# A change to a kernel

A Trainium2 kernel in raw Bass. Each change is traced through the code before it is run; then its result is given, and at the end why.

## The inputs

From the reference program:

~~~python
kernel_name = 'mk_adj_resnorm_d4_adj_64_e7ca5b'
~~~

The reference program's inputs, by name, type and shape:

~~~text
x: float32 [8192, 64]
adj: float32 [8192, 8192]
L0_gnn_t: float32 [1]
L0_gnn_B: float32 [64, 64]
L0_gnn_W1: float32 [65, 256]
L0_gnn_b1: float32 [256]
L0_gnn_W2: float32 [256, 64]
L0_gnn_b2: float32 [64]
L1_gnn_weights: float32 [4, 64, 64]
L1_gnn_bias: float32 [64]
L2_gnn_W: float32 [128, 64]
L2_gnn_b: float32 [64]
L3_gnn_weight: float32 [64, 64]
L3_gnn_bias: float32 [64]
~~~

## The kernel

This version passes the check below. Parts that the changes do not touch are left out, as marked.

~~~python
import math
from collections import namedtuple
import concourse.bass as bass
from concourse import mybir
from concourse.alu_op_type import AluOpType as ALU
Pair = namedtuple("Pair", "c k r kind I J pr opens closes first_of_block")
def block_of(k, r, NB):
    return NB - 1 - r if k % 2 else r
def sweep_groups(k, NB):
    blocks = [block_of(k, r, NB) for r in range(NB)]
    out = []
    if k == 1:
        for r in range(NB):
            single, older = ("S", r, blocks[r:]), ("P", r, blocks[:r])
# ... lines 15 to 17 left out
        order = "D2 D1 D0 D3 D4 P1 D5 P2 D6 P3 D7 P4 P5 P6 P7"
    else:
        order = "D2 D1 D0 D3 D4 P1 D5 P2 P3 D6 P4 D7 P5 P6 P7"
    for name in order.split():
        r = int(name[1:])
# ... lines 23 to 29 stand in the diff
    P = 128
    D = x_cols.shape[0]
    N = x_cols.shape[1]
    BLK = 1024
    NB = N // BLK
    G = N // P
    Q = BLK // P
    NP = 4
    NR = 6
    NH = 3
    NW = 4
    HALF = 512
    HID = w1.shape[1]
# ... lines 43 to 50 left out
    def place(name, shape, dt, at_byte=None):
        size = 2 if dt == bf16 else 4
        for n in shape[1:]:
            size *= n
        off = (at_off[0] + 31) // 32 * 32 if at_byte is None else at_byte
        if at_byte is None:
            at_off[0] = off + size
        return nc.alloc_sbuf_tensor_at(name, shape, dt, offset=off), off
    T, T_at = place("T", [P, G, 2, 2, D], f32r)
    SV, SV_at = place("SV", [P, N], f32)
    O, _ = place("O", [P, G, D], f32)
    raw, raw_at = place("raw", [P, NR, 2, BLK], f32)
    lo, _ = place("lo", [P, NR, 2, BLK], f32r, raw_at)
    hi, _ = place("hi", [P, NH, 2, BLK], f32r)
# ... lines 65 to 79 stand in the diff
    hb_sb, _ = place("hb_sb", [P, 3, HC], f32)
    eye, _ = place("eye", [P, P], f32)
    pick1, _ = place("pick1", [P, D + 1], f32)
    comb2, _ = place("comb2", [P, 2 * D], f32)
# ... lines 84 to 93 stand in the diff
    RD, _ = place("RD", [P, G], f32)
    st1, _ = place("st1", [P, Q], f32)
    st2, _ = place("st2", [P, Q], f32)
    st3, _ = place("st3", [P, Q], f32)
    w_bias, _ = place("w_bias", [P, 1], f32)
    spare, _ = place("spare", [P, 1], f32)
    S, _ = place("S", [P, G, 2 * D], f32r, SV_at)
    block_bytes = Q * 4 * D * 4
    M, _ = place("M", [P, Q, BLK], bf16, T_at + 6 * block_bytes)
    Wf, _ = place("Wf", [P, NW, BLK], f32r, T_at + 4 * block_bytes)
    assert at_off[0] <= nc.sbuf_usable_end, (at_off, nc.sbuf_usable_end)
    sem = nc.alloc_semaphore
    raw_in = [sem(f"raw_in{s}") for s in range(NR)]
    hi_done, lo_done = sem("hi_done"), sem("lo_done")
    hi_used, pair_done = sem("hi_used"), sem("pair_done")
    sv_act, sv_dve = sem("sv_act"), sem("sv_dve")
    ut_act, ut_dve = sem("ut_act"), sem("ut_dve")
    comb_done, psf_free = sem("comb_done"), sem("psf_free")
    h_done, tanh_done = sem("h_done"), sem("tanh_done")
    x_done, tp_done, tt_done, w_done = sem("x_done"), sem("tp_done"), sem("tt_done"), sem("w_done")
    xo_done, tpx_done, tx_done = sem("xo_done"), sem("tpx_done"), sem("tx_done")
    var_ready, sd_ready = sem("var_ready"), sem("sd_ready")
# ... lines 116 to 122 stand in the diff
    pool_ready, const_ready = sem("pool_ready"), sem("const_ready")
    half = [sem(f"half{h}") for h in range(2)]
    rank_done, wt_done, weigh_done = sem("rank_done"), sem("wt_done"), sem("weigh_done")
    ot_done, rows_done, rows_used = sem("ot_done"), sem("rows_done"), sem("rows_used")
    out_ready, out_all = sem("out_ready"), sem("out_all")
    ACC = [nc.alloc_psum_tensor(f"ACC{a}", [P, BLK], f32) for a in range(2)]
    PSF = nc.alloc_psum_tensor("PSF", [P, Q, P], f32)
    PST = nc.alloc_psum_tensor("PST", [P, BLK], f32)[:]
    PSF_flat = PSF[:].rearrange("p q n -> p (q n)")
    def ph(slot):
        return slice(D * slot, D * slot + D)
    def u_slot(k):
        return (k - 1) % 2
    def cols(I):
        return slice(I * BLK, (I + 1) * BLK)
    def gs(I):
        return slice(I * Q, (I + 1) * Q)
    pairs, acc_of, group_end, row_end, group_order = [], {}, {}, {}, []
# ... lines 141 to 151 stand in the diff
                                      J == blocks[0] and pr == 0, J == blocks[-1] and pr == NP - 1, pr == 0))
            group_order.append((k, kind, r))
            group_end[k, kind, r] = row_end[k, r] = pairs[-1].c
    n_pairs = len(pairs)
    last_use = {(p.k, p.J): p.c for p in pairs}
    n_all = n_pairs + NB * NB * NP
    n_chunks = NB * G
    last_acc = acc_of[group_order[-1]]
    row_no = {}
    for k, kind, r in group_order:
        if group_end[k, kind, r] == row_end[k, r]:
            row_no[k, r] = len(row_no)
    v_count = {(k, block_of(k, r, NB)): n + 1 for (k, r), n in row_no.items()}
    at_c = {name: {} for name in ("PE", "DVE", "ACT")}
# ... lines 166 to 171 stand in the diff
        c = row_end[1, r] - 16
        due("PE", c, "hid0", 1, r)
        due("ACT", c + 3, "tanh0", 1, r)
        due("PE", c + 3, "hid1", 1, r)
        due("ACT", c + 6, "tanh1", 1, r)
    for k, kind, r in group_order:
        c = group_end[k, kind, r]
        if k > 1 and kind == "D":
            due("ACT", c - NP + (2 if r == 0 else 0), "st", k, r)
# ... lines 181 to 196 stand in the diff
            due("ACT", c + 9, "root", k, r)
            due("DVE", c + 8, "fin_b", k, r)
            due("PE", c + 10, "tp", k, r)
            due("ACT", c + 13, "tt", k, r)
            due("PE", c + 13, "w02", k, r)
            due("DVE", c + 15, "res", k, r)
        elif k < 5:
            if k == 3:
                due("DVE", c, "whole", k, r)
            if r:
                due("DVE", c + 2, "sum", k, r)
                due("ACT", c + 5, "keep", k, r)
            due("PE", c + 2, "comb", k, r)
            due("DVE", c + 5, "fin_a", k, r)
            if k == 4:
                due("ACT", c + 8, "root", k, r)
                due("DVE", c + 7, "fin_b", k, r)
        elif r < NB - 1:
            due("DVE", c - 3, "whole", k, r)
            due("PE", c - 2, "tpx", k, r)
            due("ACT", c + 1, "tx", k, r)
            if r:
                due("DVE", c + 2, "sum", k, r)
            due("PE", c + 2, "comb", k, r)
            due("DVE", c + 5, "fin_a", k, r)
            due("ACT", c + 7, "root", k, r)
            due("DVE", c + 7, "fin_b", k, r)
            due("ACT", c + 10, "root", k, r)
# ... lines 225 to 233 stand in the diff
            due("ACT", c, "tx", k, r)
            due("DVE", c + 1, "sum", k, r)
            due("PE", c + 3, "comb", k, r)
            due("DVE", c + 7, "fin_a", k, r)
            due("ACT", c + 5, "root", k, r)
            due("DVE", c + 10, "fin_b", k, r)
            due("ACT", c + 8, "root", k, r)
            due("DVE", c + 13, "fin_c", k, r)
            due("PE", c + 11, "tp", k, r)
            due("ACT", c + 12, "tt", k, r)
            due("PE", c + 13, "l3w", k, r)
            due("ACT", c + 14, "s_hi", k, r)
            due("DVE", c + 18, "s_lo", k, r)
    for I in range(NB - 1):
        c = n_pairs + (I + 1) * NP * NB - 1
        due("ACT", c + 2, "ot", 6, I)
        due("PE", c + 4, "rows", 6, I)
        due("DVE", c + 8, "out_a", 6, I)
        due("DVE", c + 9, "out_b", 6, I)
        due("DVE", c + 10, "out_c", 6, I)
        due("DVE", c + 11, "out_d", 6, I)
    def steps(engine, c):
        return at_c[engine].get(c, ())
    def numbered(engine, *names):
        count = {}
        for c in sorted(at_c[engine]):
            for step, k, r in at_c[engine][c]:
# ... lines 261 to 272 stand in the diff
    psf_got = numbered("DVE", "fin_a", "res", "s_lo")
    assert [key[1:] for key in psf_put] == [key[1:] for key in psf_got]
# ... lines 275 to 289 stand in the diff
    held_before, holder = {}, {}
# ... lines 291 to 304 stand in the diff
                    I, o = divmod(c - n_pairs, NB * NP)
                    J, pr = divmod(NB * NP - 1 - o, NP)
                s, before = c % NR, c - NR
                if 0 <= before < n_pairs:
                    sp.wait_ge(pair_done, before + 1)
                elif before >= n_pairs:
                    sp.wait_ge(half[0], 2 * (before - n_pairs) + 2)
                    sp.wait_ge(half[1], 2 * (before - n_pairs) + 2)
                sp.dma_start(raw[:, s], at[(I * NB + J) * NP + pr].rearrange(
                    "p (s i) -> p s i", s=2)).then_inc(raw_in[s], 16)
        @block.gpsimd
        def _(pool):
            for n, src in enumerate((w1_t, b1_c, t_col)):
                pool.dma_start(hb_sb[:, n, :], src).then_inc(c_hid, 16)
            for lo_p in (0, D):
                pool.dma_start(l1w_sb[lo_p:lo_p + D], l1_w).then_inc(c_rest, 16)
                pool.dma_start(l2wb[lo_p:lo_p + D], l2_w[:, D:2 * D]).then_inc(c_rest, 16)
# ... lines 322 to 335 stand in the diff
                nc.gpsimd.memset(T[:, g, 0, 1].bitcast(f32), 1.0)
                nc.gpsimd.memset(T[:, g, 1, 1].bitcast(f32), 0.0).then_inc(pool_ready, 1)
        @block.scalar
        def _(act):
            roots = [0]
            def split_hi(c):
                act.wait_ge(raw_in[c % NR], 16 * (c // NR + 1))
# ... lines 343 to 345 left out
                nc.scalar.copy(hi[:, c % NH], raw[:, c % NR]).then_inc(hi_done, 1)
            def weights(m):
# ... lines 348 to 350 left out
                nc.scalar.activation(Wf[:, m % NW, :], rank_banks[m % 2], ACT.Exp, scale=-LN2,
                                     bias=w_bias[:, 0:1]).then_inc(wt_done, 1)
# ... lines 353 to 356 left out
            def evacuate_out(I):
                act.wait_ge(weigh_done, (I + 1) * G)
                nc.scalar.copy(OT[:], out_acc[I % 2]).then_inc(ot_done, 1)
            def step(what, k, r):
                I, u, v = block_of(k, r, NB), ph(u_slot(k)), ph(1 - u_slot(k))
                if what == "diag":
                    part = v if r < NB - 1 else slice(0, P)
                    act.wait_ge(pair_done, group_end[k, "D", r] + 1)
                    nc.scalar.copy(SV[part, cols(I)], ACC[acc_of[k, "D", r]][part, :]).then_inc(sv_act, 1)
                elif what == "st":
                    act.wait_ge(v_done, v_count[k - 1, I])
                    if k == 3:
                        act.wait_ge(pair_done, d_end[d_turn[k, r] - 2] + 1)
                        src, dst = T[:, gs(I), :, u_slot(k)], ST[d_turn[k, r] % 2][:]
                    else:
# ... lines 372 to 392 stand in the diff
                    else:
                        act.wait_ge(comb_done, combs["comb", k, r])
                    nc.scalar.copy(SV[v, cols(I)], ACC[acc_of[k, "P", r]][v, :]).then_inc(sv_act, 1)
                elif what in ("tanh0", "tanh1"):
                    c = int(what[-1])
                    if c == 0:
                        act.wait_ge(const_ready, 1)
                        if r:
                            act.wait_ge(res_done, r)
                    act.wait_ge(h_done, 2 * r + c + 1)
                    nc.scalar.activation(hT[:, c, :], PST, ACT.Tanh, bias=hb_sb[:, 0, c:c + 1]).then_inc(
                        tanh_done, 1)
                elif what == "root":
                    root()
                elif what == "tt":
                    act.wait_ge(tp_done, tps["tp", k, r])
                    src = PSF_flat if (k, r) == (5, NB - 1) else PST
                    nc.scalar.copy(TT[:], src[0:D, :]).then_inc(tt_done, 1)
                elif what == "tx":
                    act.wait_ge(tpx_done, r + 1)
                    nc.scalar.copy(TX[:], PST[0:D, :]).then_inc(tx_done, 1)
                elif what == "s_hi":
                    act.wait_ge(w_done, NB + r + 1)
                    nc.scalar.activation(S[:, gs(I), 0:D], PSF[:, :, 0:D], ACT.Copy, scale=SCALE).then_inc(
# ... lines 417 to 427 stand in the diff
                else:
                    weights(2 * (c - n_pairs))
                    weights(2 * (c - n_pairs) + 1)
                for args in steps("ACT", c):
# ... lines 432 to 435 left out
            nc.scalar.activation(RD[:], RS[:], ACT.Sqrt).then_inc(sd_ready, 1)
            for I in range(NB):
                act.wait_ge(out_ready, I + 1)
                act.dma_start(out[I], O[:, gs(I), :]).then_inc(out_all, 16)
            act.wait_ge(out_all, 16 * NB)
        @block.vector
        def _(dve):
            links, roots = [0], [0]
            tt, ts = nc.vector.tensor_tensor, nc.vector.tensor_scalar
            stt, copy = nc.vector.scalar_tensor_tensor, nc.vector.tensor_copy
            a0, a1 = ph(0), ph(1)
            def link(ins):
                links[0] += 1
                ins.then_inc(dve_chain, 1)
                dve.wait_ge(dve_chain, links[0])
            def over_feats(col):
                return col.unsqueeze(2).broadcast_to([P, Q, D])
            def over_rows(row):
                return row.unsqueeze(1).broadcast_to([P, Q, D])
            def first_operand(b):
                g = gs(block_of(1, b, NB))
                dve.wait_ge(c_x[b], 16)
                link(copy(T[:, g, 0, 0], O[:, g]))
                tt(T[:, g, 1, 0], O[:, g], T[:, g, 0, 0].bitcast(f32), ALU.subtract).then_inc(t_init, 1)
                dve.wait_ge(c_bias, 16)
                dve.wait_ge(t_init, b + 1)
# ... lines 462 to 477 stand in the diff
                nc.vector.memset(w_bias[:], -LN2 * (127 - CUT + MARK))
                ts(comb4[:], l1w_sb[:, 3, :], 2.0, None, ALU.mult).then_inc(const_ready, 1)
# ... lines 480 to 498 stand in the diff
                if m % 2 == 0:
                    dve.wait_ge(raw_in[c % NR], 16 * (c // NR + 1))
                if m >= Q - 1:
                    dve.wait_ge(rank_done, m - Q + 2)
                for h in range(2):
                    part = slice(h * HALF, (h + 1) * HALF)
                    src = raw[:, c % NR, 1 - m % 2, part]
                    if m % G == 0:
                        ins = ts(M[:, (m + 1) % Q, part], src, 0.0, None, ALU.not_equal)
                    else:
                        dve.wait_ge(half[h], m)
                        ins = stt(M[:, (m + 1) % Q, part], src, 0.0, M[:, m % Q, part], ALU.not_equal, ALU.add)
                    ins.then_inc(half[h], 1)
            def row_sums():
                link(nc.vector.tensor_reduce(st1[:], xr[:], AX, ALU.add))
            def centre():
                row_sums()
                link(stt(xr[:], over_feats(st1[:]), -1.0 / D, xr[:], ALU.mult, ALU.add))
                link(tt(sq[:], xr[:], xr[:], ALU.mult))
                link(nc.vector.tensor_reduce(st1[:], sq[:], AX, ALU.add))
                ts(st1[:], st1[:], 1.0 / D, EPS, ALU.mult, ALU.add).then_inc(var_ready, 1)
            def rooted():
                roots[0] += 1
                dve.wait_ge(sd_ready, roots[0])
            def scale():
                rooted()
                link(nc.vector.reciprocal(st3[:], st2[:]))
# ... lines 526 to 531 stand in the diff
                g, f0, f1 = gs(I), PSF[:, :, 0:D], PSF[:, :, D:2 * D]
                dve.wait_ge(comb_done, combs["comb", k, r])
                if k == 1:
                    link(copy(RS[:, g], PSF[:, :, D]))
                    link(tt(sq[:], PST[:, 0:Q * D].rearrange("p (q d) -> p q d", q=Q), over_feats(RS[:, g]),
                            ALU.mult))
                    tt(xr[:], f0, sq[:], ALU.subtract).then_inc(psf_free, 1)
                    dve.wait_ge(psf_free, psf_put["comb", k, r])
                    link(tt(xr[:], xr[:], O[:, g, :], ALU.add))
                    centre()
                elif k == 2:
                    write_v(k, I, f0).then_inc(v_done, 1)
                    tt(O[:, g, :], O[:, g, :], f1, ALU.add).then_inc(psf_free, 1)
                elif k == 3:
                    link(tt(xr[:], f0, xo[:], ALU.subtract))
                    write_v(k, I, xr[:]).then_inc(v_done, 1)
                    tt(O[:, g, :], O[:, g, :], f1, ALU.add).then_inc(psf_free, 1)
                elif k == 4:
                    tt(xr[:], f0, O[:, g, :], ALU.add).then_inc(psf_free, 1)
                    dve.wait_ge(psf_free, psf_put["comb", k, r])
                    centre()
                else:
                    link(tt(sq[:], f1, over_feats(RD[:, g]), ALU.mult))
                    if r:
# ... lines 556 to 562 stand in the diff
                if k == 5:
                    rooted()
                    link(ts(st3[:], st2[:], L2_EPS, None, ALU.max))
                    link(nc.vector.reciprocal(st3[:], st3[:]))
                    link(stt(xr[:], xr[:], 0.0, over_feats(st3[:]), ALU.max, ALU.mult))
                    link(tt(xr[:], xr[:], xo[:], ALU.add))
                    centre()
                else:
                    ins = scale()
                    if k == 1:
                        ins.then_inc(x_done, 1)
                        dve.wait_ge(x_done, block_of(1, I, NB) + 1)
                    else:
                        link(ins)
                    write_v(k, I, xr[:]).then_inc(v_done, 1)
            def step(what, k, r):
                I, u = block_of(k, r, NB), ph(u_slot(k))
                g = gs(I)
                if what == "consts":
# ... lines 582 to 592 stand in the diff
                    tt(SV[u, cols(I)], SV[u, cols(I)], ACC[acc_of[k, "D", r]][u, :], ALU.add).then_inc(sv_dve, 1)
                elif what == "sum":
                    part = u if k < 5 else slice(0, P)
                    dve.wait_ge(pair_done, group_end[k, "P", r] + 1)
                    dve.wait_ge(sv_act, act_sv["diag", k, r])
                    if r < NB - 1:
                        dve.wait_ge(sv_dve, dve_sv["diag", k, r])
                    tt(SV[part, cols(I)], SV[part, cols(I)], ACC[acc_of[k, "P", r]][part, :], ALU.add).then_inc(
                        sv_dve, 1)
                elif what == "whole":
                    dve.wait_ge(v_done, v_count[1 if k == 3 else 4, I])
                    src = T[:, g, :, 1 if k == 3 else 0].bitcast(f32)
                    ins = tt(xo[:], src[:, :, 0], src[:, :, 1], ALU.add)
                    if k == 5:
# ... lines 607 to 612 stand in the diff
                    fin_b(k, I)
                elif what == "fin_c":
                    link(scale())
                    copy(O[:, g, :], xr[:]).then_inc(x_done, 1)
# ... lines 617 to 622 stand in the diff
                    tt(O[:, g, :], O[:, g, :], over_rows(bias[:, 1, :]), ALU.add).then_inc(res_done, 1)
                elif what == "s_lo":
                    dve.wait_ge(shi_done, r + 1)
                    stt(S[:, g, D:2 * D], PSF[:, :, 0:D], SCALE, S[:, g, 0:D].bitcast(f32), ALU.mult,
                        ALU.subtract).then_inc(s_done, 1)
# ... lines 628 to 637 left out
            def out_a(I):
                dve.wait_ge(rows_done, I + 1)
                tt(xr[:], out_acc[I % 2][:, 0:Q * D].rearrange("p (q d) -> p q d", q=Q), O[:, gs(I), :],
                   ALU.add).then_inc(rows_used, 1)
# ... lines 642 to 657 left out
                for args in steps("DVE", c):
# ... lines 659 to 663 left out
            ts(RS[:], RS[:], 1.0 / D, EPS, ALU.mult, ALU.add).then_inc(var_ready, 1)
            rooted()
            link(nc.vector.reciprocal(RD[:], RD[:]))
            for I in range(NB):
                tt(O[:, gs(I), :], O[:, gs(I), :], over_feats(RD[:, gs(I)]), ALU.mult).then_inc(out_ready, 1)
        @block.tensor
        def _(pe):
            mm = nc.tensor.matmul
# ... lines 672 to 676 left out
            def operand_there(p):
                if p.k == 1:
                    if p.r == 0:
                        pe.wait_ge(t_init, p.c // NP + 1)
                        pe.wait_ge(pool_ready, p.c // NP + 1)
                    elif p.kind == "P":
                        pe.wait_ge(v_done, v_count[1, p.J])
                elif p.kind == "D" or p.k == 5:
                    pe.wait_ge(st_done, act_st["st", p.k, block_of(p.k, p.J, NB)])
                else:
                    pe.wait_ge(v_done, v_count[p.k, p.J])
            def multiply(p):
                k, key = p.k, (p.k, p.kind, p.r)
                acc = ACC[acc_of[key]]
                g = p.J * Q + 2 * p.pr
                if k == 3 and p.kind == "D":
                    ws = [[ST[d_turn[k, p.r] % 2][:, 2 * p.pr + s].rearrange("p t d -> p (t d)")] for s in range(2)]
                else:
# ... lines 695 to 705 stand in the diff
                    for i, w in enumerate(ws[s]):
# ... lines 707 to 728 stand in the diff
                return last
            def pst_free(what, r):
                for (name, k, row), n in pst_turn.items():
                    if n == pst_turn[what, 5, r] - 1:
                        if name == "tp":
                            pe.wait_ge(tt_done, tps[name, k, row])
                        else:
                            pe.wait_ge(tx_done, row + 1)
            def step(what, k, r):
                I = block_of(k, r, NB)
                qs = [slice(I * BLK + q * P, I * BLK + (q + 1) * P) for q in range(Q)]
# ... lines 740 to 746 stand in the diff
                    else:
                        pe.wait_ge(tanh_done, 2 * r + 1)
                    for h in range(2):
                        part = slice(h * HALF, (h + 1) * HALF)
# ... lines 751 to 767 stand in the diff
                    if k == 5:
                        pe.wait_ge(tx_done, r + 1)
                    if psf_put["comb", k, r] > 1:
                        pe.wait_ge(psf_free, psf_put["comb", k, r] - 1)
                    for q in range(Q):
                        if k == 1:
                            part = slice(q * P, (q + 1) * P)
                            mm(PSF[:, q, 0:D + 1], UT[:, part], pick1[:], start=True, stop=False)
                            for c in range(HC):
                                last = mm(PSF[:, q, 0:D], hT[:, c, part], w2_sb[:, c, :], start=False,
                                          stop=c == HC - 1)
                        elif k < 4:
                            last = mm(PSF[:, q, :], SV[:, qs[q]], (comb2, comb3)[k - 2][:], start=True, stop=True)
                        elif k == 4:
                            last = mm(PSF[:, q, 0:D], SV[:, qs[q]], comb4[:], start=True, stop=True)
                        else:
                            mm(PSF[:, q, :], TX[:, q * P:(q + 1) * P], l2w_sb[:], start=True, stop=False)
                            last = mm(PSF[:, q, D:2 * D], SV[:, qs[q]], l2wb[:], start=False, stop=True)
                    last.then_inc(comb_done, 1)
                elif what == "tp":
                    pe.wait_ge(x_done, tps["tp", k, r])
                    if (k, r) == (5, NB - 1):
                        pe.wait_ge(psf_free, psf_put["comb", k, r])
                        transpose(PSF_flat, xr).then_inc(tp_done, 1)
                    else:
                        if k == 5:
                            pst_free(what, r)
                        transpose(PST, xr).then_inc(tp_done, 1)
                elif what in ("w02", "l3w"):
                    pe.wait_ge(tt_done, tps["tp", k, r])
                    pe.wait_ge(psf_free, psf_put[what, k, r] - 1)
                    for q in range(Q):
                        last = mm(PSF[:, q, 0:D], TT[:, q * P:(q + 1) * P], (w02 if what == "w02" else l3w_sb)[:],
                                  start=True, stop=True)
                    last.then_inc(w_done, 1)
                elif what == "tpx":
                    pe.wait_ge(xo_done, r + 1)
                    pst_free(what, r)
                    transpose(PST, xo).then_inc(tpx_done, 1)
                elif what == "rows":
                    rows_out(r)
            def rank(m):
# ... lines 810 to 816 left out
                for i, (mat, slot, h) in enumerate(terms):
                    part = slice(h * HALF, (h + 1) * HALF)
                    ins = mm(rank_banks[m % 2][:, part], rank_b[:, mat, :], M[:, slot, part], start=i < 2,
                             stop=i >= len(terms) - 2)
                ins.then_inc(rank_done, 1)
            def weigh(m):
                I, o = divmod(m, G)
                g = G - 1 - o
                if I == 0 and o % Q == 0:
                    pe.wait_ge(s_done, o // Q + 1)
# ... lines 827 to 829 left out
                for h in range(2):
                    part = slice(h * HALF, (h + 1) * HALF)
                    ins = mm(out_acc[I % 2][:, part], S[:, g, :], Wf[:, m % NW, part], start=o == 0, stop=o == G - 1)
                ins.then_inc(weigh_done, 1)
# ... lines 834 to 840 stand in the diff
                multiply(p)
                for args in steps("PE", p.c):
                    step(*args)
            for counter, n in readers(*holder[1 - last_acc]):
                pe.wait_ge(counter, n)
            for m in range(n_chunks):
# ... lines 847 to 852 left out
                if m % 2:
                    for args in steps("PE", n_pairs + m // 2):
                        step(*args)
            weigh(n_chunks - 2)
# ... lines 857 to 863 stand in the diff
    P, BLK = 128, 1024
    c = np.ascontiguousarray
    x, adj = np.asarray(x), np.asarray(adj)
    N, D = x.shape
    NB, Q = N // BLK, BLK // P
# ... lines 869 to 874 stand in the diff
        "x_rows": c(x.reshape(N // P, P, D).transpose(1, 0, 2)),
        "x_cols": c(x.T),
        "t_col": c(np.broadcast_to(np.asarray(L0_gnn_t).reshape(1, 1), (P, HID // P))),
        "b_t": c(np.asarray(L0_gnn_B).T),
        "w1": c(w1[:D]),
        "w1_t": c(w1[D].reshape(HID // P, P).T),
        "b1_c": c(np.asarray(L0_gnn_b1).reshape(HID // P, P).T),
        "w2": c(np.asarray(L0_gnn_W2).reshape(HID // P, P, D).transpose(1, 0, 2)),
        "bias_rows": c(np.broadcast_to(np.stack([np.asarray(b) for b in (
            L0_gnn_b2, L1_gnn_bias, L2_gnn_b, L3_gnn_bias)])[None], (P, 4, D))),
        "l1_w": c(np.asarray(L1_gnn_weights).transpose(1, 0, 2)),
        "l2_w": c(np.asarray(L2_gnn_W).reshape(2, D, D).transpose(1, 0, 2)).reshape(D, 2 * D),
# ... lines 887 to 892 stand in the diff
    out = nc.dram_tensor("out_0", (N // 1024, 128, 8, D), mybir.dt.float32, kind="ExternalOutput").ap()
    graph_layers(nc, *args, out)
def kernel(**inputs):
    import numpy as np
# ... lines 897 to 899 left out
    N, D = inputs["x"].shape
# ... lines 901 to 903 left out
    return np.ascontiguousarray(np.asarray(r.results[0]["out_0"]).transpose(0, 2, 1, 3)).reshape(N, D)
~~~

## The check

Each version is built for the chip and then run in the instruction-level simulator with its race detector on. The run must end, and the outputs must be finite and agree with the reference within bounds. A version can fail by a data race, a semaphore race, a deadlock, NaN or inf, wrong values, a read of memory that it has not written, or a refusal by the build. The simulator fills memory that was never written with NaN and refuses most reads of bytes that still belong to an earlier tile. The race detector takes semaphore waits and drains, with what follows from them, as order. Queue order serves between TensorE's matmuls and transposes, except in the row-tile case below; on another engine it does not order a compute instruction's write after an earlier compute instruction's read, whatever the distance. It also counts as data races, when nothing orders them, two engines on one PSUM bank and 32-partition quadrant, reads included; two matmuls from different row tiles of one tiling mode into one bank and quadrant; and two Pool instructions in which different Q7 cores both read or both write the same 16 partitions, the cores being counted from each operand's start partition. A wait on an engine's compute instruction covers its earlier compute instructions. Most reads of SBUF or PSUM bytes last written under another tensor's name are refused, padding included.

## Change 1, to the kernel above

~~~diff
--- before.py
+++ after.py
@@ -23,7 +23,7 @@
         out.append((name[0], r, [blocks[r]] if name[0] == "D" else blocks[:r]))
     return out
 def graph_layers(nc, at, x_rows, x_cols, t_col, b_t, w1, w1_t, b1_c, w2, bias_rows, l1_w, l2_w, l3_w,
-                 ident, rank_mats, out):
+                 ident, rank_mats, drop, out):
     f32, f32r, bf16 = mybir.dt.float32, mybir.dt.float32r, mybir.dt.bfloat16
     ACT = mybir.ActivationFunctionType
     AX = mybir.AxisListType.X
@@ -65,15 +65,17 @@
     UT, UT_at = place("UT", [P, BLK], f32)
     TT, _ = place("TT", [D, BLK], f32, UT_at)
     OT, _ = place("OT", [P, BLK], f32, UT_at)
-    GS, GS_at = place("GS", [P, BLK], f32)
-    ST = [place(f"ST{b}", [P, Q, 2, D], f32r, byte)[0] for b, byte in enumerate((UT_at, GS_at))]
-    TX, _ = place("TX", [D, BLK], f32, GS_at)
+    ST1, GS_at = place("ST1", [P, Q, 2, D], f32r)
+    ST = [place("ST0", [P, Q, 2, D], f32r, UT_at)[0], ST1]
+    TX, _ = place("TX", [D + 1, BLK], f32, GS_at)
     hT, hT_at = place("hT", [P, HC, BLK], f32)
     xr, _ = place("xr", [P, Q, D], f32, hT_at)
     sq, _ = place("sq", [P, Q, D], f32, hT_at + 4 * Q * D)
     xo, _ = place("xo", [P, Q, D], f32, hT_at + 8 * Q * D)
     l1w_sb, _ = place("l1w_sb", [P, 4, D], f32, hT_at)
     rank_f, _ = place("rank_f", [P, 2, P], f32, hT_at + 16 * D)
+    drop_sb, _ = place("drop_sb", [D, P], f32, hT_at + 16 * D + 8 * P)
+    pre, _ = place("pre", [D, 2 * D], f32, hT_at + 16 * D + 12 * P)
     w1_sb, _ = place("w1_sb", [D, HID], f32)
     w2_sb, _ = place("w2_sb", [P, HC, D], f32)
     bt_sb, _ = place("bt_sb", [D, D], f32)
@@ -84,10 +86,10 @@
     comb3, _ = place("comb3", [P, 2 * D], f32)
     comb4, _ = place("comb4", [P, D], f32)
     w02, _ = place("w02", [D, D], f32)
-    l2w_sb, _ = place("l2w_sb", [D, 2 * D], f32)
+    l2w_sb, _ = place("l2w_sb", [D + 1, 2 * D], f32)
     l2wb, _ = place("l2wb", [P, D], f32)
     l3w_sb, _ = place("l3w_sb", [D, D], f32)
-    ones_st, _ = place("ones_st", [P, P], f32r)
+    both, _ = place("both", [P, D], f32)
     rank_b, _ = place("rank_b", [P, 2, P], bf16)
     bias, _ = place("bias", [P, 4, D], f32)
     RS, _ = place("RS", [P, G], f32)
@@ -116,7 +118,7 @@
     v_done, t_init, res_done = sem("v_done"), sem("t_init"), sem("res_done")
     shi_done, s_done = sem("shi_done"), sem("s_done")
     st_done = sem("st_done")
-    gs_done, gs_used = sem("gs_done"), sem("gs_used")
+    mix_done, mix_used = sem("mix_done"), sem("mix_used")
     dve_chain, pool_chain = sem("dve_chain"), sem("pool_chain")
     c_x, c_bias = [sem(f"c_x{b}") for b in range(NB)], sem("c_bias")
     c_hid, c_rest, c_w, c_xc = sem("c_hid"), sem("c_rest"), sem("c_w"), sem("c_xc")
@@ -141,11 +143,8 @@
     turn = 0
     for k in range(1, 6):
         for kind, r, blocks in sweep_groups(k, NB):
-            if k == 1:
-                acc_of[k, kind, r] = 0 if kind == "P" or r == 0 else 1
-            else:
-                acc_of[k, kind, r] = turn % 2
-                turn += 1
+            acc_of[k, kind, r] = turn % 2
+            turn += 1
             for J in blocks:
                 for pr in range(NP):
                     pairs.append(Pair(len(pairs), k, r, kind, block_of(k, r, NB), J, pr,
@@ -166,6 +165,9 @@
     def due(engine, c, step, k, r):
         at_c[engine].setdefault(c, []).append((step, k, r))
     due("DVE", 8, "consts", 1, 0)
+    due("PE", 12, "mix", 1, 0)
+    due("DVE", 16, "mixed", 1, 0)
+    due("DVE", group_end[4, "D", 1], "one", 4, 0)
     for b in range(1, NB):
         due("DVE", (b - 1) * NP, "t_init", 0, b)
     for r in range(NB):
@@ -181,16 +183,18 @@
             if r < NB - 1:
                 due("DVE", c + 2, "diag", k, r)
             due("ACT", c + 3, "diag", k, r)
-        if k == 1 and kind == "P" and r >= 3:
-            due("ACT", c + 3, "early", k, r)
-            due("PE", c + 2, "flush", k, r)
+        if k == 1 and c != row_end[k, r]:
+            due("ACT", c + 3, "ut", k, r)
+            if kind == "P":
+                due("ACT", c + 3, "keep", k, r)
         if c != row_end[k, r]:
             continue
         if k == 1:
-            due("ACT", c + 2, "ut", k, r)
-            if r:
+            if r == 0:
+                due("ACT", c + 2, "ut", k, r)
+            else:
                 due("DVE", c + 2, "ut", k, r)
-            if 0 < r < 3:
+            if kind == "P":
                 due("ACT", c + 2, "keep", k, r)
             due("PE", c + 3, "comb", k, r)
             due("DVE", c + 6, "fin_a", k, r)
@@ -225,9 +229,9 @@
             due("DVE", c + 10, "fin_c", k, r)
             due("PE", c + 11, "tp", k, r)
             due("ACT", c + 14, "tt", k, r)
-            due("PE", c + 14, "l3w", k, r)
-            due("ACT", c + 17, "s_hi", k, r)
-            due("DVE", c + 17, "s_lo", k, r)
+            due("PE", c + 16, "l3w", k, r)
+            due("ACT", c + 20, "s_hi", k, r)
+            due("DVE", c + 19, "s_lo", k, r)
         else:
             due("DVE", c - 3, "whole", k, r)
             due("PE", c - 2, "tpx", k, r)
@@ -261,12 +265,12 @@
                 if step in names:
                     count[step, k, r] = len(count) + 1
         return count
-    act_sv = numbered("ACT", "diag", "early", "keep")
+    act_sv = numbered("ACT", "diag", "keep")
     dve_sv = numbered("DVE", "diag", "sum")
     act_st = numbered("ACT", "st")
     d_turn = {(k, r): n for n, (k, kind, r) in enumerate(key for key in group_order if key[1] == "D")}
     d_end = {n: group_end[k, "D", r] for (k, r), n in d_turn.items()}
-    act_ut = numbered("ACT", "early", "ut")
+    act_ut = numbered("ACT", "ut")
     dve_ut = numbered("DVE", "ut")
     combs = numbered("PE", "comb")
     psf_put = numbered("PE", "comb", "w02", "l3w")
@@ -275,15 +279,13 @@
     tps, whole_no = numbered("PE", "tp"), numbered("DVE", "whole")
     pst_turn = numbered("PE", "tp", "tpx")
     def sv_kept(k, I):
-        r = block_of(k, I, NB)
-        return act_sv["early" if k == 1 and r >= 3 else "keep", k, r]
+        return act_sv["keep", k, block_of(k, I, NB)]
     def readers(k, kind, r):
         if k == 1:
-            if kind == "S":
-                return [(ut_act, act_ut["ut", k, r])] + ([(ut_dve, dve_ut["ut", k, r])] if r >= 3 else [])
-            if r >= 3:
-                return [(sv_act, act_sv["early", k, r]), (ut_act, act_ut["early", k, r])]
-            return [(ut_dve, dve_ut["ut", k, r]), (sv_act, act_sv["keep", k, r])]
+            kept = [(sv_act, act_sv["keep", k, r])] if kind == "P" else []
+            if r and group_end[k, kind, r] == row_end[k, r]:
+                return kept + [(ut_dve, dve_ut["ut", k, r])]
+            return kept + [(ut_act, act_ut["ut", k, r])]
         if kind == "D":
             return [(sv_act, act_sv["diag", k, r])] + ([(sv_dve, dve_sv["diag", k, r])] if r < NB - 1 else [])
         return [(sv_dve, dve_sv["sum", k, r])] + ([(sv_act, act_sv["keep", k, r])] if k < 5 else [])
@@ -291,14 +293,17 @@
     for key in group_order:
         held_before[key] = holder.get(acc_of[key])
         holder[acc_of[key]] = key
-    def dve_sums(p):
-        return (0, 1) if p.k == 1 and p.kind == "P" else ()
     rank_banks = (ACC[1 - last_acc][:], ACC[last_acc][:])
     out_acc = (PST, PSF_flat)
     with nc.Block() as block:
         @block.sync
         def _(sp):
             for c in range(n_all):
+                if c < NB * NP and c % NP == 0:
+                    g = gs(pairs[c].J)
+                    sp.dma_start(O[:, g], x_rows[:, g]).then_inc(c_x[c // NP], 16)
+                    if c == 0:
+                        sp.dma_start(bias[:], bias_rows).then_inc(c_bias, 16)
                 if c < n_pairs:
                     I, J, pr = pairs[c].I, pairs[c].J, pairs[c].pr
                 else:
@@ -322,14 +327,14 @@
             pool.dma_start(rank_f[:], rank_mats).then_inc(c_rest, 16)
             pool.dma_start(eye[:], ident).then_inc(c_rest, 16)
             pool.dma_start(bt_sb[:], b_t).then_inc(c_rest, 16)
-            for dst, src in ((w1_sb[:], w1), (w2_sb[:], w2), (l2w_sb[:], l2_w), (l3w_sb[:], l3_w)):
+            pool.dma_start(drop_sb[:], drop).then_inc(c_rest, 16)
+            for dst, src in ((w1_sb[:], w1), (w2_sb[:], w2), (l2w_sb[0:D], l2_w), (l3w_sb[:], l3_w),
+                             (l2w_sb[D:D + 1, 0:D], bias_rows[0:1, 2, :])):
                 pool.dma_start(dst, src).then_inc(c_w, 16)
             pool.dma_start(SV[0:D, :], x_cols).then_inc(c_xc, 16)
-            nc.gpsimd.memset(ones_st[:, ph(0)].bitcast(f32), 0.0)
-            nc.gpsimd.memset(ones_st[:, ph(1)].bitcast(f32), 1.0)
             nc.gpsimd.memset(pick1[:], 0.0).then_inc(pool_chain, 1)
             pool.wait_ge(pool_chain, 1)
-            nc.gpsimd.memset(pick1[D:D + 1, D:D + 1], 1.0).then_inc(pool_chain, 1)
+            nc.gpsimd.memset(l2w_sb[D:D + 1, D:2 * D], 0.0).then_inc(pool_chain, 1)
             pool.wait_ge(pool_chain, 2)
             for b in range(NB):
                 g = gs(block_of(1, b, NB))
@@ -372,21 +377,12 @@
                         act.wait_ge(pair_done, last_use[k - 1, I] + 1)
                         src, dst = T[:, gs(I), 1, u_slot(k)], T[:, gs(I), 0, 1 - u_slot(k)]
                     nc.scalar.copy(dst, src.bitcast(f32)).then_inc(st_done, 1)
-                elif what == "early":
-                    act.wait_ge(pair_done, group_end[k, "P", r] + 1)
-                    acc = ACC[acc_of[k, "P", r]]
-                    nc.scalar.copy(SV[v, cols(I)], acc[v, :]).then_inc(sv_act, 1)
-                    act.wait_ge(w_done, r)
-                    nc.scalar.copy(UT[u, :], acc[u, :]).then_inc(ut_act, 1)
                 elif what == "ut":
-                    part = slice(0, P) if r < 3 else v
-                    if 0 < r < 3:
-                        act.wait_ge(gs_used, r)
-                    else:
-                        act.wait_ge(pair_done, group_end[k, "S", r] + 1)
+                    kind = "S" if r < 3 else "P"
+                    act.wait_ge(pair_done, group_end[k, kind, r] + 1)
                     if r:
                         act.wait_ge(w_done, r)
-                    nc.scalar.copy(UT[part, :], ACC[acc_of[k, "S", r]][part, :]).then_inc(ut_act, 1)
+                    nc.scalar.copy(UT[:], ACC[acc_of[k, kind, r]][:]).then_inc(ut_act, 1)
                 elif what == "keep":
                     if k == 1:
                         act.wait_ge(pair_done, group_end[k, "P", r] + 1)
@@ -417,11 +413,6 @@
                         shi_done, 1)
                 elif what == "ot":
                     evacuate_out(r)
-            for b in range(NB):
-                g = gs(block_of(1, b, NB))
-                act.dma_start(O[:, g], x_rows[:, g]).then_inc(c_x[b], 16)
-                if b == 0:
-                    act.dma_start(bias[:], bias_rows).then_inc(c_bias, 16)
             for c in range(n_all):
                 if c < n_pairs:
                     split_hi(c)
@@ -462,16 +453,18 @@
                 link(tt(O[:, g], O[:, g], over_rows(bias[:, 0, :]), ALU.add))
             def consts():
                 dve.wait_ge(c_hid, 48)
-                dve.wait_ge(c_rest, 16 * 7)
+                dve.wait_ge(c_rest, 16 * 8)
                 dve.wait_ge(pool_ready, 1)
                 link(tt(hb_sb[:, 0, :], hb_sb[:, 0, :], hb_sb[:, 2, :], ALU.mult))
                 tt(hb_sb[:, 0, :], hb_sb[:, 0, :], hb_sb[:, 1, :], ALU.add)
                 copy(rank_b[:], rank_f[:])
                 copy(pick1[a0, 0:D], bt_sb[:])
+                copy(pick1[a1, D:D + 1], eye[a1, P - 1:P])
                 tt(w02[:], l1w_sb[a0, 0, :], l1w_sb[a0, 2, :], ALU.subtract)
-                copy(comb2[a0, 0:D], eye[a0, 0:D])
-                copy(comb2[a1, 0:D], eye[a1, D:2 * D])
-                tt(comb2[:, D:2 * D], l1w_sb[:, 1, :], l1w_sb[:, 3, :], ALU.subtract)
+                copy(both[a0, :], eye[a0, 0:D])
+                copy(both[a1, :], eye[a1, D:2 * D])
+                copy(pre[:, 0:D], eye[a0, 0:D])
+                tt(pre[:, D:2 * D], l1w_sb[a0, 1, :], l1w_sb[a0, 3, :], ALU.subtract)
                 ts(comb3[a0, 0:D], eye[a0, 0:D], 2.0, None, ALU.mult)
                 ts(comb3[a1, 0:D], eye[a1, D:2 * D], 2.0, None, ALU.mult)
                 ts(comb3[:, D:2 * D], l1w_sb[:, 2, :], 2.0, None, ALU.mult)
@@ -480,19 +473,6 @@
             def split_lo(c):
                 p = pairs[c]
                 dve.wait_ge(hi_done, c + 1)
-                for s in dve_sums(p):
-                    first = p.opens and s == 0
-                    if first:
-                        if p.r > 1:
-                            dve.wait_ge(gs_used, p.r - 1)
-                        link(copy(GS[:], raw[:, c % NR, s]))
-                    else:
-                        ins = tt(GS[:], GS[:], raw[:, c % NR, s], ALU.add)
-                        if p.closes and s == 1:
-                            ins.then_inc(gs_done, 1)
-                            dve.wait_ge(gs_done, p.r)
-                        else:
-                            link(ins)
                 tt(lo[:, c % NR], raw[:, c % NR], hi[:, c % NH].bitcast(f32), ALU.subtract).then_inc(lo_done, 1)
             def count(m):
                 c = n_pairs + m // 2
@@ -526,6 +506,8 @@
                 return tt(xr[:], xr[:], over_feats(st3[:]), ALU.mult)
             def write_v(k, I, src):
                 dst = T[:, gs(I), :, 1 - u_slot(k)]
+                if k == 1:
+                    dst, src = dst[:, :, :, 0:D - 1], src[:, :, 0:D - 1]
                 link(copy(dst[:, :, 0], src))
                 return tt(dst[:, :, 1], src, dst[:, :, 0].bitcast(f32), ALU.subtract)
             def fin_a(k, r, I):
@@ -556,7 +538,6 @@
                         dve.wait_ge(tp_done, tps["tp", k, r - 1])
                     tt(xr[:], f0, sq[:], ALU.add).then_inc(psf_free, 1)
                     dve.wait_ge(psf_free, psf_put["comb", k, r])
-                    link(tt(xr[:], xr[:], over_rows(bias[:, 2, :]), ALU.add))
                     link(stt(sq[:], xr[:], 0.0, xr[:], ALU.max, ALU.mult))
                     nc.vector.tensor_reduce(st1[:], sq[:], AX, ALU.add).then_inc(var_ready, 1)
             def fin_b(k, I):
@@ -582,11 +563,17 @@
                     consts()
                 elif what == "t_init":
                     first_operand(r)
+                elif what == "mixed":
+                    dve.wait_ge(mix_done, 1)
+                    copy(comb2[:], PSF[:, 0, :]).then_inc(mix_used, 1)
+                elif what == "one":
+                    dve.wait_ge(pair_done, group_end[3, "D", NB - 1] + 1)
+                    nc.vector.memset(TX[D:D + 1, :], 1.0)
                 elif what == "ut":
                     kind = "P" if r < 3 else "S"
-                    dve.wait_ge(ut_act, act_ut["ut" if r < 3 else "early", k, r])
+                    dve.wait_ge(ut_act, act_ut["ut", k, r])
                     dve.wait_ge(pair_done, group_end[k, kind, r] + 1)
-                    tt(UT[u, :], UT[u, :], ACC[acc_of[k, kind, r]][u, :], ALU.add).then_inc(ut_dve, 1)
+                    tt(UT[:], UT[:], ACC[acc_of[k, kind, r]][:], ALU.add).then_inc(ut_dve, 1)
                 elif what == "diag":
                     dve.wait_ge(pair_done, group_end[k, "D", r] + 1)
                     dve.wait_ge(sv_act, sv_kept(k - 1, I))
@@ -607,6 +594,7 @@
                         ins.then_inc(xo_done, 1)
                     else:
                         link(ins)
+                        link(copy(xo[:, :, D - 1], RS[:, g]))
                 elif what == "fin_a":
                     fin_a(k, r, I)
                 elif what == "fin_b":
@@ -617,6 +605,7 @@
                 elif what == "res":
                     link(ts(RD[:, g], RS[:, g], 1.0, 1.0, ALU.add, ALU.max))
                     nc.vector.reciprocal(RD[:, g], RD[:, g])
+                    copy(RS[:, g], xr[:, :, D - 1])
                     dve.wait_ge(w_done, r + 1)
                     tt(O[:, g, :], xr[:], PSF[:, :, 0:D], ALU.add).then_inc(psf_free, 1)
                     dve.wait_ge(psf_free, psf_put["w02", k, r])
@@ -695,11 +684,9 @@
                     ws = [[T[:, g + s, t].rearrange("p t d -> p (t d)") for t in range(2)] for s in range(2)]
                     if k > 1 and (p.kind == "D" or k == 5):
                         ws = [w[:1] for w in ws]
-                opens = p.opens
-                closes = p.closes and not (k == 1 and p.kind == "S" and p.r in (1, 2))
                 if p.first_of_block:
                     operand_there(p)
-                if opens:
+                if p.opens:
                     open_acc(key)
                 pe.wait_ge(hi_done, p.c + 1)
                 for s in range(2):
@@ -707,22 +694,14 @@
                         for h in range(2):
                             part = slice(h * HALF, (h + 1) * HALF)
                             ins = mm(acc[:, part], w, hi[:, p.c % NH, s, part],
-                                     start=opens and s == 0 and i == 0, stop=False)
+                                     start=p.opens and s == 0 and i == 0, stop=False)
                 ins.then_inc(hi_used, 1)
                 pe.wait_ge(lo_done, p.c + 1)
                 for s in range(2):
                     for h in range(2):
                         part = slice(h * HALF, (h + 1) * HALF)
-                        ins = mm(acc[:, part], ws[s][0], lo[:, p.c % NR, s, part], start=False, stop=closes and s == 1)
+                        ins = mm(acc[:, part], ws[s][0], lo[:, p.c % NR, s, part], start=False, stop=p.closes and s == 1)
                 ins.then_inc(pair_done, 1)
-                if k == 1 and p.kind == "P" and p.r in (1, 2) and p.closes:
-                    flush(p.r, True)
-            def flush(r, last):
-                pe.wait_ge(gs_done, r)
-                for h in range(2):
-                    part = slice(h * HALF, (h + 1) * HALF)
-                    ins = mm(ACC[1][:, part], ones_st[:].bitcast(f32), GS[:, part], start=False, stop=last)
-                ins.then_inc(gs_used, 1)
             def transpose(dst, src):
                 for q in range(Q):
                     last = mm(dst[0:D, q * P:(q + 1) * P], src[:, q, :], eye[:], start=True, stop=True)
@@ -740,7 +719,7 @@
                 if what in ("hid0", "hid1"):
                     c = int(what[-1])
                     if c == 0 and r == 0:
-                        pe.wait_ge(c_w, 64)
+                        pe.wait_ge(c_w, 80)
                         pe.wait_ge(c_xc, 16)
                     elif c == 0:
                         pe.wait_ge(tt_done, r)
@@ -751,17 +730,19 @@
                         last = mm(PST[:, part], w1_sb[:, c * P:(c + 1) * P],
                                   SV[0:D, I * BLK + h * HALF:I * BLK + (h + 1) * HALF], start=True, stop=True)
                     last.then_inc(h_done, 1)
-                elif what == "flush":
-                    flush(r, False)
+                elif what == "mix":
+                    pe.wait_ge(const_ready, 1)
+                    mm(PSF[:, 0, :], drop_sb[:], pre[:], start=True, stop=True).then_inc(mix_done, 1)
                 elif what == "comb":
                     if k == 1:
-                        pe.wait_ge(const_ready, 1)
+                        pe.wait_ge(mix_used, 1)
                         pe.wait_ge(tanh_done, 2 * r + 2)
                         for q in range(Q):
                             mm(PST[:, q * D:(q + 1) * D], SV[0:D, qs[q]], bt_sb[:], start=True, stop=True)
-                        pe.wait_ge(ut_act, act_ut["ut", k, r])
                         if r:
                             pe.wait_ge(ut_dve, dve_ut["ut", k, r])
+                        else:
+                            pe.wait_ge(ut_act, act_ut["ut", k, r])
                     else:
                         pe.wait_ge(sv_act, act_sv["diag", k, r])
                         pe.wait_ge(sv_dve, dve_sv["sum" if r else "diag", k, r])
@@ -834,7 +815,7 @@
             def rows_out(I):
                 pe.wait_ge(ot_done, I + 1)
                 for q in range(Q):
-                    last = mm(out_acc[I % 2][:, q * D:(q + 1) * D], OT[:, q * P:(q + 1) * P], comb2[:, 0:D],
+                    last = mm(out_acc[I % 2][:, q * D:(q + 1) * D], OT[:, q * P:(q + 1) * P], both[:],
                               start=True, stop=True)
                 last.then_inc(rows_done, 1)
             for p in pairs:
@@ -857,7 +838,7 @@
             weigh(n_chunks - 1)
             rows_out(NB - 1)
 _INS = ["at", "x_rows", "x_cols", "t_col", "b_t", "w1", "w1_t", "b1_c", "w2", "bias_rows", "l1_w", "l2_w",
-        "l3_w", "ident", "rank_mats"]
+        "l3_w", "ident", "rank_mats", "drop"]
 def lay_out(x, adj, L0_gnn_t, L0_gnn_B, L0_gnn_W1, L0_gnn_b1, L0_gnn_W2, L0_gnn_b2, L1_gnn_weights,
             L1_gnn_bias, L2_gnn_W, L2_gnn_b, L3_gnn_weight, L3_gnn_bias):
     import numpy as np
@@ -869,6 +850,9 @@
     w1 = np.asarray(L0_gnn_W1)
     HID = w1.shape[1]
     later = np.tril(np.ones((P, P), np.float32), -1) - 256 * np.eye(P, dtype=np.float32)
+    drop = np.eye(D, dtype=np.float32)
+    drop[D - 1] -= 1
+    drop[D - 1, D - 1] = drop[:, D - 1] = 0
     return {
         "at": c(adj.reshape(NB, BLK, NB, 4, Q // 4, P).transpose(0, 2, 3, 5, 4, 1)).reshape(
             NB * NB * 4, P, (Q // 4) * BLK),
@@ -887,6 +871,7 @@
         "l3_w": c(np.asarray(L3_gnn_weight)),
         "ident": np.eye(P, dtype=np.float32),
         "rank_mats": c(np.stack([later, 1 - later], 1)),
+        "drop": c(np.tile(drop, (1, 2))),
     }
 def build(nc, arrays, N, D):
     args = [nc.dram_tensor(f"in_{n}", arrays[n].shape, mybir.dt.float32, kind="ExternalInput").ap() for n in _INS]
~~~

### Trace

1. The hunks in order.
- Signature and `_INS` gain `drop`.
- `GS` goes; `ST1` is placed on those bytes; `TX` grows to `D + 1` rows; `drop_sb` and `pre` are laid over `hT`.
- `l2w_sb` grows to `D + 1` rows; `ones_st` gives way to `both`.
- `gs_done`/`gs_used` become `mix_done`/`mix_used`.
- `acc_of` alternates by `turn` in sweep 1 too.
- New steps `mix` (PE), `mixed` and `one` (DVE); `early` and `flush` go; `ut` and `keep` are rescheduled; `l3w`, `s_hi` and `s_lo` move.
- `readers`, `sv_kept` and the numberings follow; `dve_sums` goes.
- The x and bias loads move from ACT to SP.
- Pool: a `drop` load, a row load and a memset of `l2w_sb[D]`; the `ones_st` memsets go.
- ACT `ut` copies all of UT; DVE `ut` adds over all 128 partitions.
- `consts` builds `both` and `pre`; `write_v` skips the last column for k=1; `RS` stashes that column; the DVE bias add goes.
- PE: `flush` removed, `c_w` 80, `comb` waits changed, `rows_out` uses `both`.
- Host: `drop` is built and tiled.

2. Sizes, with D=64, BLK=1024, Q=8, NB=8. ST1 is 8\*2\*64\*4 = 4096 bytes, as GS was. `drop_sb` lies at hT+2048 for 512 bytes and `pre` at hT+2560 for 512, behind `l1w_sb` (1024) and `rank_f` (1024). `both` is 256 bytes against 512 for `ones_st`. The footprint shrinks.

3. Can tanh overwrite `pre` before `mix` reads it? S0 has 32 pairs, so row_end[1,0]=31 and `hid0` runs at PE step 15; `mix` runs at 12. `tanh0` waits `h_done` >= 1, a matmul issued after `mix`, and a wait on an engine's compute instruction covers its earlier compute instructions. `mix` itself waits `const_ready`, after the `pre` writes and after `c_rest` >= 128, which is eight loads: two l1w, two l2wb, rank_f, eye, bt, drop. That closes it.

4. Meaning of `mix`: `out[m] = sum_k drop[k,m] pre[k]`, which gives `pre[m]-pre[63]` for m<63 and zero at 63, in both halves. Sweep 1's result is centred, so its feature 63 is minus the sum of the rest. The column holding 1 or 0 lands on accumulator partitions 127 and 63, both of weight zero. Right values. `comb2` is copied after `mix_done`, and `comb` waits `mix_used` before PSF is rewritten.

5. Degree: `pick1` now takes partition 127 through `eye[a1, P-1:P]`. S blocks hold ones in slot 1; P blocks keep column 63 of slot 1 at 1 (high part) and 0 (low part), because `write_v` leaves it. UT row 127 is S plus P degree, provided both groups are added over all partitions, as the new `ut` does.

6. The `RS` stash: `link(ts(RD[:, g], RS[:, g]...))` finishes its read before `copy(RS[:, g], xr[:, :, D - 1])`. The later `psf_free` wait covers the copy, and `whole` for k=3 reads it into `xo` after `link(ins)`. Ordered.

7. `TX[D:D+1]` is set to 1 under its own name after `pair_done` for the last k=3 D group, the last reader of ST1. The k=5 `comb` comes after many `lo_done` waits that cover the memset. `l2w_sb[D]` is filled by a load counted in `c_w` (5\*16=80) and by a Pool memset ahead of `pool_ready`, and PE waits on both. The product adds the bias to f0 and zero to f1.

8. Do the moved SP loads stall? `c_x[b]` is issued at SP trip 4b, after `pair_done` >= 4b-6. DVE waits for it at step 4b-4, with the lo parts through pair 4b-4 done. For b=2, SP needs pairs 0 and 1, which need only block 0's operand. For b=7 it needs pairs through 21, block 5. No cycle.

9. Accumulators in sweep 1: S0=0, S1=1, P1=0, S2=1, P2=0, P3=1, S3=0, then P on 1 and S on 0. S2 reopens bank pair 1, held by S1, whose reader `ut` is due at ACT S1end+3; S2 opens at S1end+5. The hi ring of three lets ACT get there. P3's `ut` waits `w_done` >= 3; row 2's `w02` is due at row_end+13 and this `ut` at +15. No deadlock. `readers` lists both parties for P1: `kept + ut_dve`. Lines 810 to 816 are not printed, so the rank entry is not judged.

10. Who reads ACC after P1? Two engines are due at the same pair, P1end+2: `due("DVE", c + 2, "ut", k, r)` and `due("ACT", c + 2, "keep", k, r)`. DVE executes `tt(UT[:], UT[:], ACC[acc_of[k, kind, r]][:], ALU.add)` with kind "P" for r<3: ACC[0], partitions 0 to 127, both banks. ACT executes `nc.scalar.copy(SV[v, cols(I)], ACC[acc_of[k, "P", r]][v, :])` with v = 64 to 127 of the same ACC[0]. Before the change DVE read only `[u, :]`, partitions 0 to 63, so the quadrants were disjoint.

11. Does a wait order the two? ACT's `keep` for k=1 waits only `pair_done >= group_end[1,"P",1]+1`. The `comb_done` wait belongs to the other branch, k>1. DVE's `ut` waits `ut_act`, the copy of S1 made about four pairs earlier, and the same `pair_done`. Its preceding `split_lo(c+2)` waits `hi_done` for c+3, raised by ACT's split before `keep`, not after it. The next `hi_done`, which would cover `keep`, is awaited only at DVE step c+3. In the other direction ACT waits `hi_used` and `pair_done` from PE; PE first waits `ut_dve` in `comb` at c+3, after pair c+3, and nothing ACT needs at c+2 depends on that. The two reads are unordered.

12. Is read against read harmless? The Trainium skill's PSUM page says ScalarE and VectorE on one bank and 32-partition quadrant collide, reads included, and colliding readers can get wrong data. The check counts it too. Quadrants 2 and 3 of ACC[0]'s banks are shared.

13. Other rows: P2 (r=2) repeats the fault on ACC[0]. For r >= 3 ACT does both `ut` and `keep` on P, while DVE reads the S group in the other accumulator. For k>1, `sum` reads the u half when k<5 and `keep` follows `comb_done`. The fault is confined to r=1 and r=2.

14. Weighing: the algebra, counts, aliasing and slot order close. What remains is the full-height DVE add over P1's accumulator beside ACT's `keep` of partitions 64 to 127, with no semaphore between them. It is met at the end of row 1 of sweep 1, and its lack of order does not depend on timing. The forecast is a PSUM bank conflict reported as a data race.

Verdict before the run: it fails with a data race (chance of passing: 4 in 100).

### Result

The version was refused by the build.

~~~text
AssertionError: tensor_copy partition size mismatch: AP[0] has 65 partitions, AP[1] has 64 partitions
  line 879, in build: graph_layers(nc, *args, out)
  line 343, in graph_layers: @block.scalar
  line 423, in _: step(*args)
  line 409, in step: nc.scalar.copy(TX[:], PST[0:D, :]).then_inc(tx_done, 1)
~~~

## Trying a fix

The message puts AP[0] at 65 partitions and AP[1] at 64, in `nc.scalar.copy(TX[:], PST[0:D, :])`. With D = 64 the change grew `TX` from `[D, BLK]` to `[D + 1, BLK]`, so `TX[:]` now names 65 partitions, while `PST[0:D, :]` still names 64. The copy must name `TX[0:D, :]`; row D belongs to the memset of step `one`. The matmul keeps `TX` whole against the 65 rows of `l2w_sb`, and no other printed copy names either tensor whole. Behind this refusal stands the fault of trace steps 10 to 13: for r = 1 and 2, ACT `keep` and DVE `ut` read one accumulator's partitions 64 to 127 unordered. A wait of `keep` on `ut_dve` supplies that order and leaves the full-height add.

~~~diff
--- before.py
+++ after.py
@@ -387,4 +387,6 @@
                     if k == 1:
                         act.wait_ge(pair_done, group_end[k, "P", r] + 1)
+                        if r < 3:
+                            act.wait_ge(ut_dve, dve_ut["ut", k, r])
                     else:
                         act.wait_ge(comb_done, combs["comb", k, r])
@@ -407,5 +409,5 @@
                 elif what == "tx":
                     act.wait_ge(tpx_done, r + 1)
-                    nc.scalar.copy(TX[:], PST[0:D, :]).then_inc(tx_done, 1)
+                    nc.scalar.copy(TX[0:D, :], PST[0:D, :]).then_inc(tx_done, 1)
                 elif what == "s_hi":
                     act.wait_ge(w_done, NB + r + 1)
~~~

Both sides of the copy now have 64 partitions, and row 64 keeps its ones. The new wait closes no cycle: DVE `ut` at c+2 needs `hi_done` c+3, raised before `keep`, the earlier ACT `ut`, and pair c. For r >= 3 ACT reads P alone. The vector and tensor blocks had not been built when the refusal came, so a shape fault or a race there may still show; the recounted waits speak against it. Chance of passing: 80 in 100.

The patched version passed the check.

The run confirms that the copy of 64 rows builds and that the new wait closes no cycle; the patched version was not run on a chip. The patch cures the refusal. By the code it also orders the reads of `keep` and `ut`, though neither edit was run alone. It gives up their overlap for r = 1 and 2: ScalarE waits for the add. A wait on `sv_act` before VectorE's add would serve too.

## Why change 1 failed

The rule that decides the refusal comes from the message: both sides of a copy must have equal partition counts. Before the change `TX` was `[D, BLK]`, so the whole-tile name fitted its source.

The second fault has its own rule, from the check and the Trainium skill's PSUM page: two engines may not read one PSUM bank and 32-partition quadrant at once. Before the change, VectorE's `[u, :]` kept its add to the lower two quadrants.

On a chip. The build refuses this version, so no program exists and nothing reaches a chip.

The trace in hindsight. Step 7 followed `TX[D:D+1]` through the memset, `pair_done` and the bias product, but never quoted the copy that fills the rest of `TX`. It needed the printed declaration `[D + 1, BLK]` beside that unchanged line. Step 14 weighed the algebra, counts, aliasing and slot order, and left operand heights out.

The race of steps 10 to 12 is a separate fault. The code supports it, but no run showed it: the build stopped first, and the patched version carries the wait `act.wait_ge(ut_dve, dve_ut["ut", k, r])`. The forecast of a data race was therefore wrong about the result even with that finding right, because a build refusal comes before any race report.

To carry over. When a change alters a tile's partition count, look up every use that takes all its partitions, written `X[:]` or `X[:, part]`, also in lines that the diff leaves alone, and compare the new count with that of the other operand.
